# A change to a kernel

A Trainium2 kernel in Tile for eight cores. Each change is traced through the code before it is run; then its result is given, and at the end why.

## The inputs

From the reference program:

~~~python
kernel_name = 'mk_recurrent_d1_jaxref_r4_7fabcd'
_drawn_inputs = setup_float32
def setup_float32(seed: int=0):
    np.random.seed(seed)
    _w = jnp.asarray
    def _L0_attn_setup():
        import jax, jax.numpy as jnp
        import numpy as np
        B, S, D = (4, 512, 256)
        SCALE = 1.0 / np.sqrt(D)
        key = jax.random.key(0)
        k1, k2, k3 = jax.random.split(key, 3)
        x = jax.random.normal(k1, (B, S, D), dtype=jnp.float32)
        bound = 1.0 / np.sqrt(D)
        W_qk = jax.random.uniform(k2, (D, D), minval=-bound, maxval=bound, dtype=jnp.float32)
        W_v = jax.random.uniform(k3, (D, D), minval=-bound, maxval=bound, dtype=jnp.float32)
        alibi_slope = jnp.full((1,), 0.5, dtype=jnp.float32)
        return {'x': x, 'W_qk': W_qk, 'W_v': W_v, 'alibi_slope': alibi_slope}
    _L0_attn_in = _L0_attn_setup()
    def _L0_ffn_setup():
        import math
        import jax, jax.numpy as jnp
        import numpy as np
        B, S, D, F, E = (8, 512, 256, 1024, 8)
        CAPACITY_FACTOR = 1.0
        key = jax.random.key(0)
        k1, k2, k3, k4 = jax.random.split(key, 4)
        x = jax.random.normal(k1, (B, S, D), dtype=jnp.float32)
        Wr = jax.random.normal(k2, (D, E), dtype=jnp.float32) * (1.0 / math.sqrt(D))
        W1 = jax.random.normal(k3, (E, D, F), dtype=jnp.float32) * (1.0 / math.sqrt(D))
        W2 = jax.random.normal(k4, (E, F, D), dtype=jnp.float32) * (1.0 / math.sqrt(F))
        return {'x': x, 'Wr': Wr, 'W1': W1, 'W2': W2}
    _L0_ffn_in = _L0_ffn_setup()
    _d = {'L0_attn_x': _L0_attn_in['x'], 'L0_attn_W_qk': _L0_attn_in['W_qk'], 'L0_attn_W_v': _L0_attn_in['W_v'], 'L0_attn_alibi_slope': _L0_attn_in['alibi_slope'], 'L0_ffn_Wr': _L0_ffn_in['Wr'], 'L0_ffn_W1': _L0_ffn_in['W1'], 'L0_ffn_W2': _L0_ffn_in['W2']}
    _x0 = _d['L0_attn_x']
    _d['L0_attn_x'] = jax.random.normal(jax.random.fold_in(jax.random.key(0), 1), (2, 2048, 256), dtype=_x0.dtype)
    del _x0
    return _d
def setup_float32(seed=0):
    import zlib
    import numpy as np
    out = dict(_drawn_inputs(seed))
    spreads = {}
    factors = {'L0_attn_W_qk': 3.262}
    for name, (base, spread) in spreads.items():
        noise = np.random.default_rng([zlib.crc32(name.encode()), seed]).standard_normal(out[name].shape)
        drawn = base * np.exp(spread * noise) if base else spread * noise
        out[name] = jnp.asarray(drawn.astype(out[name].dtype))
    for name, factor in factors.items():
        out[name] = (out[name] * factor).astype(out[name].dtype)
    return out
def setup_inputs():
    return {k: jnp.asarray(v).astype(jnp.bfloat16) for k, v in setup_float32(0).items()}
~~~

## The kernel

This version passes the check below. Parts that the changes do not touch are left out, as marked.

~~~python
import numpy as np
import concourse.bass as bass
from concourse import mybir
from concourse.libnrt import PhysicalAddress
from concourse.replica_groups import logical_to_physical_core_id, get_dma_mask_from_physical
BF = mybir.dt.bfloat16
F32 = mybir.dt.float32
I32 = mybir.dt.int32
ALU = mybir.AluOpType
ACT = mybir.ActivationFunctionType
AX = mybir.AxisListType
ENG = mybir.EngineType
D = 256
F = 1024
E = 8
CAP = 512
EPS = 1e-5
PHASES = (0, 1, 3, 2)
BANKS = {'b': 3, 't': 2, 'm': 2}
DIRECT = (2,)
def input_shard_spec():
    ax = ("core_a", "core_b", "hbm")
    return {"L0_ffn_W1": (ax, None, None), "L0_ffn_W2": (ax, None, None)}
def _percore():
    t = np.zeros((8, 8), np.float32)
    for c in range(8):
        t[c, 0] = c - 8
        t[c, 1] = -128 * (c % 4)
        t[c, 2] = c // 4
        t[c, 3:7] = [16 * (c // 4) + 4 * j + c % 4 for j in range(4)]
    return t
ORDER = """
39g 11v 7t 13v 43g 9t 17v 8s 15v 10v 12v 14v 18v k2 19t 16v 20s 21s 23v 24v 25v 26v 27v 22v 28v 75v 29g 77s 31g 78g 76v 44v 41s 40g 42v k6 79t 80s 46v
129g 93v 47v k1 81t 48v 94v 49t 45v 50t 82s 103g 51v 52s 104v 105g 106s k2 83t 53v 54v 96g 97s 55t 95v 85t 57v 98v 111g 84s 107t 59v 109t 112v 86s
113g 56t 60v 108v 110s 61g 114v 99t 58v 120s 119v 101t 63v 244t 100s 67v 121g 64v 68v 71v 208t 102s 65g 245v 122s 115t 117t 72v 209v 116s 193t 69g
118s 145v 242t 194v 146s 246t 73g 243v 147t 123t 157s 206t 148v 247v 124s 158g 149t 169v 159t 151t 207v 150s 170g 125t 160v 152s 225t 181v 130v 126s
171t 161t 182v 172v 195v 132v 183t 131v 163t 133v 162s 210v 184v 87v 226v 196s 153t 164v 211s 185t 88v 154v 165t 197v 155g 186s 212v 89s 267s 90v 187t
166v 91v 173t 167g 188v 175t 174s 92v 198v 213v 189t 176s 177t 190s 191g 248t 178s 134t 179g 249v 199t 214t 200s 223t 135v 250v 215v 251s 136t 201t
224v 216t 127t 137v 217v 227t 138v 128v 218t 139v 141v 142v 140v 143v 219t 228v 254t 144v 220s 229v 256t 252v 268g 255v 230s 202t 257v 258t 203v 260t
259v 283g 204t 261v 221t 205s 253v 231v 233t 222v 235t 298g 234v 262t 236v 270s 271v 313g 232v 272v 263t 273v 285s 286v 287v 237t 264s 288v 300s 238v
265t 239t 266s 315s 301v 240t 302v 316v 303v 241s 317t 318v 319v
"""
class _Plan:
    def __init__(self):
        self.ops, self.writer, self.readers = [], {}, {}
    def __call__(self, engs, fn, r="", w="", dur=0.0, pre=0.0, lat=0.0, ps=None, bias=0.0):
        if isinstance(engs, str):
            engs = {engs: dur}
        r, w = r.split(), w.split()
        i = len(self.ops)
        deps = sorted({p for k in r for p in self.writer[k]})
        self.ops.append(dict(i=i, engs=engs, fn=fn, deps=deps, pre=pre, lat=lat, ps=ps, bias=bias, r=r, w=w))
        for k in r:
            self.readers.setdefault(k, []).append(i)
        for k in w:
            self.writer.setdefault(k, []).append(i)
            if k in ("rxq", "stq"):
                self.writer[k] = [i]
        return i
def kernel(tc, ins, outs):
    nc = tc.nc
    x, out = ins["L0_attn_x"], outs[0]
    xf = x[:, :, :].rearrange("b s d -> (b s) d")
    of = out[:, :, :].rearrange("b s d -> (b s) d")
    pid = nc.sync.partition_id()
    pcore = nc.inline_tensor(_percore(), name="pcore_tab")
    with (
        tc.sbuf_pool(name="sb", bufs=1) as sb,
        tc.tile_pool(name="dr", bufs=1, space=bass.MemoryType.DRAM) as dr,
        tc.psum_pool(name="pb", bufs=BANKS["b"]) as pb,
        tc.psum_pool(name="pt", bufs=BANKS["t"]) as pt,
        tc.psum_pool(name="pm", bufs=BANKS["m"]) as pm,
        tc.psum_pool(name="pw", bufs=1) as pw,
    ):
        V, S, G, T = nc.vector, nc.scalar, nc.gpsimd, nc.tensor
        eng_of = {"v": V, "s": S, "g": G, "t": T}
        tiles = {}
        def new(name, shape, dtype=F32):
            tiles[name] = sb.tile(shape, dtype, name=name)
            return tiles[name]
        def bank(tag, name, shape, dtype=F32):
            tiles[name] = {"b": pb, "t": pt, "m": pm}[tag].tile(shape, dtype, name=name, tag=tag)
            return tiles[name]
        st_own, em_own = new("st_own", [128, 8]), new("em_own", [128, 4])
        st_all, em_all = new("st_all", [128, 8, 8]), new("em_all", [128, 8, 4])
        fin = [new(f"fin{j}", [128, 8, D], BF) for j in range(4)]
        gbuf = dr.tile([4, 8, 128, D], BF, name="gbuf")
        def iota(t, pattern, mul):
            G.iota(t[:], pattern=pattern, base=0, channel_multiplier=mul, allow_small_or_imprecise_dtypes=True)
        pmi = new("pmi", [128, 128])
        iota(pmi, [[1, 128]], -1)
        iota8 = new("iota8", [128, 8])
# ... lines 93 to 97 left out
        ) as cc:
            sem_e, sem_g, sem_f, sem_s = cc.sems[0], cc.sems[1:5], cc.sems[5:10], cc.sems[10]
            with tc.manual_schedule(engines={ENG.PE, ENG.Activation, ENG.DVE, ENG.Pool}):
# ... lines 101 to 107 left out
                slb = new("slb", [128, 1], BF)
                S.dma_start(out=slb[:], in_=ins["L0_attn_alibi_slope"][:].unsqueeze(0).broadcast_to([128, 1]))
                for h in range(2):
                    nc.sync.dma_start(out=xo[h][:], in_=xv[bass.ds(bsel, 1), bass.ds(ksel, 1), :, 2 * h:2 * h + 2].rearrange("b k p j d -> (b k p) j d"))
                pc = new("pc", [128, 8])
                nc.sync.dma_start(out=pc[:], in_=pcore[bass.ds(pid, 1), :].broadcast_to([128, 8]))
                xb = [new(f"xb{c}", [128, 4, D], BF) for c in range(4)]
                xbs = xf[bass.ds(bsel * 2048, 2048), :].rearrange("(c t p) d -> c p t d", t=4, p=128)
# ... lines 116 to 119 left out
                w1s = ins["L0_ffn_W1"][0, :, :].rearrange("(a p) (h f) -> h p a f", p=128, h=2)
                for c in (1, 2):
                    nc.sync.dma_start(out=xb[c][:], in_=xbs[c])
                w2 = new("w2", [128, 8, D], BF)
                wv = new("wv", [128, 2, D], BF)
                warm = new("warm", [128, 512], BF)
                V.memset(warm[:], 0.0)
                wact = new("wact", [128, 2])
                V.memset(wact[:], 1.0)
                S.activation(out=wact[:, 0:1], in_=wact[:, 0:1], func=ACT.Ln)
                wp = pw.tile([128, 512], F32, name="wp")
                def keep_clock(n):
                    for _ in range(n):
                        T.matmul(wp[:], lhsT=warm[:, 0:128], rhs=warm[:], start=True, stop=True)
                iota32 = new("iota32", [32, 1])
                iota(iota32, [[0, 1]], 1)
                rel = new("rel", [128, 512])
                iota(rel, [[1, 512]], -1)
                offs = new("offs", [128, 4])
# ... lines 139 to 158 left out
                ident = new("ident", [128, 128], BF)
                V.tensor_scalar(out=ident[:], in0=pmi[:], scalar1=0.0, scalar2=None, op0=ALU.is_equal)
                cent = new("cent", [128, 128], BF)
                V.tensor_tensor(out=cent[:], in0=ident[:], in1=negj[:], op=ALU.add)
# ... lines 163 to 168 left out
                def centered(dst_ps, w, blk):
                    for a in range(2):
                        T.matmul(dst_ps, lhsT=(cent if a == blk else negj)[:], rhs=w[:, a, :], start=(a == 0), stop=(a == 1))
# ... lines 172 to 185 left out
                def released(key, at):
                    op("x" + key, None, w=key, dur=0.0, pre=0.0, lat=at)
                for k, at in (("xo0", 3.65), ("xo1", 4.05), ("pc", 4.25), ("wqk", 5.05), ("xb0", 5.8), ("xb1", 6.6), ("xb2", 7.4)):
                    released(k, at)
                def affine(e, out_, in_, scale, bias_):
                    if e == "s":
                        S.activation(out=out_, in_=in_, func=ACT.Identity, scale=scale, bias=bias_)
                    else:
                        eng_of[e].tensor_scalar(out=out_, in0=in_, scalar1=scale, scalar2=bias_, op0=ALU.mult, op1=ALU.add)
                def copy(e, out_, in_):
                    if e == "s":
                        S.copy(out_, in_)
                    else:
                        eng_of[e].tensor_copy(out_, in_)
                def evac(src, dst, r, w, shape_view, engs):
                    op(engs, lambda e: copy(e, shape_view(dst), tiles[src][:]), r=r, w=w)
                def transposes(name, src, n, r):
                    def fn(e):
                        ps = bank("t", name, [128, n, 128], BF)
                        for t in range(n):
                            T.transpose(ps[:, t, :], src(t), ident[:])
                    op("t", fn, r=r, w=name, dur=(0.107 if name.startswith("xops") else 0.066) * n, ps=("t", name))
                EV = {"v": 0.33, "s": 0.48}
                xoT = [new(f"xoT{h}", [128, 2, 2, 128], BF) for h in range(2)]
                mvo = new("mvo", [128, 4, 2])
                def stats(t):
                    st = new(f"st{t}", [128, 6])
                    def a(e):
                        V.bn_stats(out=st[:], in_=xown[t])
                    def b(e):
                        V.bn_aggr(out=mvo[:, t, :], in_=st[:])
                    op("v", a, r=f"xo{t // 2}", w=f"st{t}", dur=0.34)
                    op("v", b, r=f"st{t}", w="mvo", dur=0.07)
# ... lines 219 to 223 left out
                def logits(e):
                    lg = bank("m", "lg", [128, 4, E])
                    for j in range(4):
                        for i in range(4):
                            T.matmul(lg[:, j, :], lhsT=xoT[j // 2][:, i // 2, j % 2, :], rhs=(wrh, wrl)[i % 2][:, i // 2, :], start=(i == 0), stop=(i == 3))
                op("t", logits, r="xoT0 xoT1", w="lg", dur=0.52, ps=("m", "lg"))
                rso, nbo = st_own[:, 0:4], st_own[:, 4:8]
                lnv = new("lnv", [128, 4])
                op("s", lambda e: S.activation(out=lnv[:], in_=mvo[:, :, 1], func=ACT.Ln, bias=epsb[:]), r="mvo", w="lnv", dur=0.19)
                op("s", lambda e: S.activation(out=rso, in_=lnv[:], func=ACT.Exp, scale=-0.5), r="lnv", w="rso", dur=0.19)
                op("v", lambda e: V.scalar_tensor_tensor(out=nbo, in0=mvo[:, :, 0], scalar=-1.0, in1=rso, op0=ALU.mult, op1=ALU.mult), r="rso mvo", w="nbo", dur=0.07)
                lmx = new("lmx", [128, 4])
                cand = new("cand", [128, 4, E])
                op("v", lambda e: V.tensor_reduce(out=lmx[:], in_=tiles["lg"][:], axis=AX.X, op=ALU.max), r="lg", w="lmx", dur=0.1)
                for j in range(4):
                    def score_expert(e, j=j):
                        i = V.scalar_tensor_tensor(out=cand[:, j, :], in0=tiles["lg"][:, j, :], scalar=lmx[:, j:j + 1], in1=iota8[:], op0=ALU.is_equal, op1=ALU.mult)
                        if j == 0:
                            state["gate"] = i
                    op("v", score_expert, r="lg lmx", w=f"cand{j} cand", dur=0.07)
                state = {}
                def argmax(e):
                    state["em"] = V.tensor_reduce(out=em_own[:], in_=cand[:], axis=AX.X, op=ALU.min)
                op("v", argmax, r="cand", w="em", dur=0.1)
                def share(e, all_, own, sem):
                    inc = cc.remote_dma_broadcast_einops(all_[:], own[:], remote_sem=sem, repeat="R p f -> S p R f")
                    cc.wait_inc(sem, inc, acquire=[all_[:]])
                def share_experts(e):
                    share(e, em_all, em_own, sem_e)
                    def after(dma):
                        tc.add_manual_dep(dma.ins, state["gate"].ins.name, mybir.DependencyInfo(mybir.DependencyClass.Sync, mybir.DependencyReason.DATA), reason="load behind the exchange")
                    for h in range(2):
                        after(nc.sync.dma_start(out=w1[h][:], in_=w1s[h]))
                    after(nc.sync.dma_start(out=xb[3][:], in_=xbs[3]))
                    after(nc.sync.dma_start(out=wv[:], in_=ins["L0_attn_W_v"][:, :].rearrange("(a p) e -> p a e", p=128)))
                    after(nc.sync.dma_start(out=w2[:], in_=ins["L0_ffn_W2"][0, :, :].rearrange("(a p) d -> p a d", p=128)))
                op("g", lambda e: share(e, st_all, st_own, sem_s), r="nbo rso", w="sents", dur=0.05)
                op("d", None, r="sents", w="exs", pre=0.25, dur=0.14, lat=0.25)
                op("g", share_experts, r="em sents", w="sent", dur=0.05)
                op("d", None, r="sent", w="ex", pre=0.25, dur=0.14, lat=0.25)
                op("ug", None, r="cand0", w="ldok", dur=0.86)
                prev = "ldok ex"
                for k, t in (("w1_0", 0.8), ("w1_1", 0.8), ("xb3", 0.8), ("wv", 0.4), ("w2", 1.6)):
                    op("d", None, r=prev, w=k, pre=-0.17 if k == "w1_0" else -0.85, dur=t, lat=0.75)
                    prev = k
                bias = [new(f"bias{o}", [128, 512]) for o in range(4)]
                for o in range(4):
                    op({"s": 0.71, "v": 0.46, "g": 0.75}, lambda e, o=o: affine(e, bias[o][:], rel[:], slope[:], sloff[:, o:o + 1]), r="em" if o else "", w=f"bias{o}" if o else "braw")
                npc = new("npc", [128, 1])
                pen = new("pen", [128, 512])
                op("g", lambda e: G.tensor_scalar(out=npc[:], in0=pc[:, 1:2], scalar1=-1.0, scalar2=None, op0=ALU.mult), r="pc", w="npc", dur=0.17)
                op({"v": 0.4}, lambda e: eng_of[e].tensor_scalar(out=pen[:], in0=rel[:], scalar1=npc[:], scalar2=-1e30, op0=ALU.is_gt, op1=ALU.mult), r="npc em", w="pen")
                op({"v": 0.6, "g": 1.22}, lambda e: eng_of[e].tensor_tensor(out=bias[0][:], in0=bias[0][:], in1=pen[:], op=ALU.add), r="pen braw", w="bias0")
                em_v = em_all[:].rearrange("p (b k) j -> p b j k", b=2)
                dm = new("dm", [128, 32], BF)
                op("v", lambda e: V.tensor_scalar(out=m33[:, 1:33].rearrange("p (b j k) -> p b j k", b=2, j=4), in0=em_v, scalar1=pc[:, 0:1], scalar2=None, op0=ALU.is_equal), r="ex pc", w="m", dur=0.15)
                op("v", lambda e: V.tensor_tensor_scan(out=sc[:, 1:33], data0=ones32[:, 0:32], data1=m33[:, 1:33], initial=0.0, op0=ALU.mult, op1=ALU.add), r="m", w="sc", dur=0.12)
                op("v", lambda e: V.tensor_tensor(out=dm[:], in0=m33[:, 1:33], in1=m33[:, 0:32], op=ALU.subtract), r="m", w="dm", dur=0.09)
                def first_slot(e):
                    T.matmul(bank("b", "bps", [32, 1])[:], lhsT=sc[:, 0:32], rhs=ones[:], start=True, stop=True)
                def column_table(e):
                    ct = bank("b", "ct", [32, 129])
                    T.matmul(ct[:, 128:129], lhsT=m33[:, 0:32], rhs=ones[:], start=True, stop=True)
                    T.matmul(ct[:, 0:128], lhsT=dm[:], rhs=tri[:], start=True, stop=True)
                op("t", first_slot, r="sc", w="bps", dur=0.04, ps=("b", "bps"))
                op("t", column_table, r="m dm", w="ct", dur=0.12, ps=("b", "ct"))
                bnd = new("bnd", [32, 1])
                op("v", lambda e: V.tensor_copy(bnd[:], tiles["bps"][:]), r="bps", w="bnd", dur=0.07)
                op({"s": 0.16, "v": 0.14}, lambda e: copy(e, tab[:, 0:129], tiles["ct"][:]), r="ct", w="tab")
                ge = [new(f"ge{h}", [32, w_], BF) for h, w_ in ((0, 128), (1, 384))]
                for h, sl, d in ((0, slice(0, 128), 0.14), (1, slice(128, 512), 0.31)):
                    op("v", lambda e, h=h, sl=sl: V.tensor_scalar(out=ge[h][:], in0=iotas[:, sl], scalar1=bnd[:, 0:1], scalar2=None, op0=ALU.is_ge), r="bnd", w=f"ge{h}", dur=d)
                dv = {}
                def slots_0(e):
                    dps = bank("b", "dps0", [128, 1, 130])
                    T.matmul(dps[:, 0, :], lhsT=ge[0][:], rhs=tab[:], start=True, stop=True)
                def slots_1(e):
                    dps = bank("b", "dps1", [128, 3, 130])
                    for t in range(3):
                        T.matmul(dps[:, t, :], lhsT=ge[1][:, t * 128:(t + 1) * 128], rhs=tab[:], start=True, stop=True)
                op("t", slots_0, r="ge0 tab", w="dps0", dur=0.12, ps=("b", "dps0"))
                op("t", slots_1, r="ge1 tab", w="dps1", dur=0.3, ps=("b", "dps1"))
                idx = [new(f"idx{t}", [128, 1], I32) for t in range(4)]
                xe = [new(f"xe{t}", [128, D], BF) for t in range(4)]
                th = [new(f"th{h}", [128, 1 + 2 * h]) for h in range(2)]
                for h in range(2):
                    op("v", lambda e, h=h: V.tensor_tensor(out=th[h][:], in0=sidx[:, h:1 + 3 * h], in1=tiles[f"dps{h}"][:, :, 128], op=ALU.subtract), r=f"dps{h}", w=f"th{h}", dur=0.07)
                for t in range(4):
                    h, i = min(t, 1), max(t - 1, 0)
                    cnt, junk = new(f"cnt{t}", [128, 1]), new(f"junk{t}", [128, 127], BF)
                    op("v", lambda e, h=h, i=i, cnt=cnt, junk=junk: V.tensor_scalar(out=junk[:], in0=tiles[f"dps{h}"][:, i, 0:127], scalar1=th[h][:, i:i + 1], scalar2=0.0, op0=ALU.is_le, op1=ALU.add, accum_out=cnt[:]), r=f"th{h} dps{h}", w=f"cnt{t}", dur=0.26)
                    op("v", lambda e, h=h, i=i, t=t, cnt=cnt: V.scalar_tensor_tensor(out=idx[t][:], in0=tiles[f"dps{h}"][:, i, 129:130], scalar=128.0, in1=cnt[:], op0=ALU.mult, op1=ALU.add), r=f"cnt{t} dps{h}", w=f"idx{t}", dur=0.07)
                    op("g", lambda e, t=t: G.indirect_dma_start(out=xe[t][:], out_offset=None, in_=xf, in_offset=bass.IndirectOffsetOnAxis(ap=idx[t][:], axis=0)), r=f"idx{t}" + (f" xeq{t - 1}" if t else ""), w=f"xeq{t}", dur=0.96)
                    op("d", None, r=f"xeq{t}", w=f"xe{t}", pre=0.5, dur=0.19, lat=0.75)
                NO = {"v": 0.26, "s": 0.49, "g": 0.53}
                xno = new("xno", [128, 4, D], BF)
# ... lines 320 to 326 left out
                def query(a):
                    def fn(e):
                        ps = bank("b", f"qps{a}", [128, 512])
                        for kk in range(2):
                            T.matmul(ps[:], lhsT=wqk[:, kk, a * 128:(a + 1) * 128], rhs=xnoT[kk][:].rearrange("p t q -> p (t q)"), start=(kk == 0), stop=(kk == 1))
                    return fn
# ... lines 333 to 337 left out
                hsum, hinv = new("hsum", [128, 4]), new("hinv", [128, 4])
                op("v", lambda e: V.tensor_tensor(out=lsh[0][:], in0=tiles["lg"][:], in1=lmx[:].unsqueeze(2).broadcast_to([128, 4, E]), op=ALU.subtract), r="lg lmx", w="lsh0", dur=0.1)
                op("v", lambda e: V.tensor_tensor(out=lsh[1][:], in0=lsh[0][:], in1=rso.unsqueeze(2).broadcast_to([128, 4, E]), op=ALU.mult), r="lsh0 rso", w="lsh1", dur=0.1)
                op("s", lambda e: S.activation(out=lsh[2][:], in_=lsh[1][:], func=ACT.Exp), r="lsh1", w="lsh2", dur=0.12)
                op("v", lambda e: V.tensor_reduce(out=hsum[:], in_=lsh[2][:], axis=AX.X, op=ALU.add), r="lsh2", w="hsum", dur=0.1)
                op("v", lambda e: V.reciprocal(out=hinv[:], in_=hsum[:]), r="hsum", w="hinv", dur=0.09)
                op("v", lambda e: V.scalar_tensor_tensor(out=hp[:], in0=hinv[:], scalar=0.5, in1=rso, op0=ALU.mult, op1=ALU.mult), r="hinv rso", w="hp", dur=0.07)
                s2 = st_all[:].rearrange("p (b k) s -> p b k s", b=2)
                sdf, sst = new("sdf", [128, 4, 8]), new("sst", [128, 4, 8])
                op("v", lambda e: V.tensor_tensor(out=sdf[:], in0=s2[:, 1], in1=s2[:, 0], op=ALU.subtract), r="exs", w="sdf", dur=0.1)
                op("v", lambda e: V.scalar_tensor_tensor(out=sst[:], in0=sdf[:], scalar=pc[:, 2:3], in1=s2[:, 0], op0=ALU.mult, op1=ALU.add), r="sdf exs pc", w="sst", dur=0.16)
                xn = [new(f"xn{c}", [128, 4, D], BF) for c in range(4)]
                xnT = [[new(f"xnT{c}{a}", [128, 4, 128], BF) for a in range(2)] for c in range(4)]
# ... lines 351 to 356 left out
                        op(EV, lambda e, a=a, c=c, nm=nm: copy(e, xnT[c][a][:], tiles[nm][:]), r=nm, w=f"xnT{c}")
                wvT = new("wvT", [128, 2, D], BF)
                transposes("wvps", lambda i: wv[:, i % 2, (i // 2) * 128:(i // 2 + 1) * 128], 4, "wv")
                op(EV, lambda e: copy(e, wvT[:].rearrange("p a (b q) -> p (a b) q", b=2), tiles["wvps"][:]), r="wvps", w="wvT")
                emf, oh, oho = new("emf", [128, 32]), new("oh", [128, E, 32], BF), new("oho", [128, 4, E], BF)
                op({"v": 0.09, "g": 0.25}, lambda e: eng_of[e].tensor_copy(emf[:].rearrange("p (b j k) -> p b j k", b=2, j=4), em_v), r="ex", w="emf")
                op({"v": 0.34}, lambda e: V.tensor_tensor(out=oh[:], in0=emf[:].unsqueeze(1).broadcast_to([128, E, 32]), in1=iota8[:].unsqueeze(2).broadcast_to([128, E, 32]), op=ALU.is_equal), r="emf", w="oh")
                op({"v": 0.1}, lambda e: V.tensor_tensor(out=oho[:], in0=em_own[:].unsqueeze(2).broadcast_to([128, 4, E]), in1=iota8[:].unsqueeze(1).broadcast_to([128, 4, E]), op=ALU.is_equal), r="em", w="oho")
                before, e128 = new("before", [32, 4]), new("e128", [128, 4])
                op({"v": 0.07}, lambda e: V.tensor_scalar(out=before[:], in0=pc[0:32, 3:7], scalar1=iota32[:], scalar2=None, op0=ALU.is_gt), r="pc em", w="before")
                op({"v": 0.07}, lambda e: V.tensor_scalar(out=e128[:], in0=em_own[:], scalar1=128.0, scalar2=1024.0, op0=ALU.mult, op1=ALU.add), r="em", w="e128")
                def column_counts(e):
                    cps = bank("m", "cps", [32, E])
                    for q in range(E):
                        T.matmul(cps[:, q:q + 1], lhsT=oh[:, q, :], rhs=ones[:], start=True, stop=True)
                op("t", column_counts, r="oh", w="cps", dur=0.25, ps=("m", "cps"))
                ccol = new("ccol", [32, 4, E], BF)
                op({"v": 0.1}, lambda e: V.tensor_tensor(out=ccol[:], in0=tiles["cps"][:].unsqueeze(1).broadcast_to([32, 4, E]), in1=before[:].unsqueeze(2).broadcast_to([32, 4, E]), op=ALU.mult), r="cps before", w="ccol")
                def ranks(e):
                    rk = bank("m", "rk", [128, 4, E])
                    flat = rk[:].rearrange("p j e -> p (j e)")
                    T.matmul(flat, lhsT=strict[:], rhs=oho[:].rearrange("p j e -> p (j e)"), start=True, stop=False)
                    T.matmul(flat, lhsT=ones32[0:32, :], rhs=ccol[:].rearrange("p j e -> p (j e)"), start=False, stop=True)
                op("t", ranks, r="oho ccol", w="rk", dur=0.12, ps=("m", "rk"))
                rnb = new("rnb", [128, 4])
                rsel, rown, big, rnk, cidx = new("rsel", [128, 4, E]), new("rown", [128, 4]), new("big", [128, 4]), new("rnk", [128, 4]), new("cidx", [128, 4], I32)
                op("v", lambda e: V.tensor_tensor(out=rsel[:], in0=tiles["rk"][:], in1=oho[:], op=ALU.mult), r="rk oho", w="rsel", dur=0.1)
                op("v", lambda e: V.tensor_reduce(out=rown[:], in_=rsel[:], axis=AX.X, op=ALU.add), r="rsel", w="rown", dur=0.1)
                rint, rdiv = new("rint", [128, 4], I32), new("rdiv", [128, 4], I32)
                op("v", lambda e: V.tensor_copy(rint[:], rown[:]), r="rown", w="rint", dur=0.07)
                op("v", lambda e: V.tensor_scalar(out=rdiv[:], in0=rint[:], scalar1=384, scalar2=None, op0=ALU.bitwise_and), r="rint", w="rdiv", dur=0.07)
                op("v", lambda e: V.tensor_scalar(out=big[:], in0=rown[:], scalar1=float(CAP), scalar2=65536.0, op0=ALU.is_ge, op1=ALU.mult), r="rown", w="big", dur=0.07)
                op("v", lambda e: V.tensor_tensor(out=rnk[:], in0=rown[:], in1=e128[:], op=ALU.add), r="rown e128", w="rnk", dur=0.07)
                op("v", lambda e: V.tensor_tensor(out=rnb[:], in0=rnk[:], in1=big[:], op=ALU.add), r="rnk big", w="rnb", dur=0.07)
                op("v", lambda e: V.scalar_tensor_tensor(out=cidx[:], in0=rdiv[:], scalar=7.0, in1=rnb[:], op0=ALU.mult, op1=ALU.add), r="rdiv rnb", w="cidx", dur=0.07)
                gs = [new(f"gs{t}", [128, D], BF) for t in range(4)]
                xeT = [new(f"xeT{t}", [128, 2, 128], BF) for t in range(4)]
                hT = [[new(f"hT{t}{h}", [128, 4, 128], BF) for h in range(2)] for t in range(4)]
                def up(t, h):
                    def fn(e):
                        ps = bank("b", f"hps{t}{h}", [128, 4, 128])
                        for fb in range(4):
                            for a in range(2):
                                T.matmul(ps[:, fb, :], lhsT=w1[h][:, a, fb * 128:(fb + 1) * 128], rhs=xeT[t][:, a, :], start=(a == 0), stop=(a == 1))
                    return fn
                def relu(t, h):
                    def fn(e):
                        if e == "s":
                            S.activation(out=hT[t][h][:], in_=tiles[f"hps{t}{h}"][:], func=ACT.Relu)
                        else:
                            V.tensor_scalar(out=hT[t][h][:], in0=tiles[f"hps{t}{h}"][:], scalar1=0.0, scalar2=None, op0=ALU.max)
                    return fn
                def down(t):
                    def fn(e):
                        ps = bank("m", f"yps{t}", [128, D])
                        for fb in range(8):
                            T.matmul(ps[:], lhsT=hT[t][fb // 4][:, fb % 4, :], rhs=w2[:, fb, :], start=(fb == 0), stop=(fb == 7))
                    return fn
                def send(t):
                    def fn(e):
                        inc = cc.remote_dma_broadcast_einops(gbuf[t], gs[t][:], remote_sem=sem_g[t], repeat="R p f -> S R p f")
                        state[f"sent{t}"] = inc
                    return fn
                for t in range(4):
                    nmu, xec = new(f"nmu{t}", [128, 1]), new(f"xec{t}", [128, D], BF)
                    def mean(e, t=t, nmu=nmu, xec=xec):
                        if e == "s":
                            S.activation(out=xec[:], in_=xe[t][:], func=ACT.Copy, scale=-1.0 / 256.0, accum_out=nmu[:])
                        else:
                            eng_of[e].tensor_scalar(out=xec[:], in0=xe[t][:], scalar1=-1.0 / 256.0, scalar2=0.0, op0=ALU.mult, op1=ALU.add, accum_out=nmu[:])
                    def center(e, t=t, nmu=nmu, xec=xec):
                        if e == "s":
                            S.activation(out=xec[:], in_=xe[t][:], func=ACT.Identity, bias=nmu[:])
                        else:
                            eng_of[e].tensor_scalar(out=xec[:], in0=xe[t][:], scalar1=nmu[:], scalar2=None, op0=ALU.add)
                    op({"s": 0.45, "v": 0.33}, mean, r=f"xe{t}", w=f"nmu{t}")
                    op({"s": 0.45, "v": 0.2, "g": 0.45}, center, r=f"nmu{t} xe{t}", w=f"xec{t}")
                    transposes(f"xeps{t}", lambda a, xec=xec: xec[:, a * 128:(a + 1) * 128], 2, f"xec{t}")
                    op({"v": 0.2, "s": 0.35}, lambda e, t=t: copy(e, xeT[t][:], tiles[f"xeps{t}"][:]), r=f"xeps{t}", w=f"xeT{t}")
                    for h in range(2):
                        op("t", up(t, h), r=f"xeT{t} w1_{h}", w=f"hps{t}{h}", dur=0.53, ps=("b", f"hps{t}{h}"))
                        op({"s": 0.48, "v": 0.6}, relu(t, h), r=f"hps{t}{h}", w=f"hT{t}{h}")
                    op("t", down(t), r=f"hT{t}0 hT{t}1 w2", w=f"yps{t}", dur=1.05, ps=("m", f"yps{t}"))
                    op({"s": 0.26, "v": 0.34}, lambda e, t=t: copy(e, gs[t][:], tiles[f"yps{t}"][:]), r=f"yps{t}", w=f"gs{t}")
                    op("g", send(t), r=f"gs{t}", w=f"gsq{t}", dur=0.1)
                    op("d", None, r=f"gsq{t}", w=f"gr{t}", pre=0.25, dur=1.46, lat=0.2)
                def attend_out(j):
                    def project(e):
                        oT = state[f"oT{j}"]
                        ps = bank("m", f"spo{j}", [128, D])
                        for a in range(2):
                            T.matmul(ps[:], lhsT=oT[:, a, :], rhs=wvT[:, a, :], start=(a == 0), stop=(a == 1))
                    op("t", project, r=f"oT{j} wvT" + (f" gg{j}" if j in DIRECT else ""), w=f"spo{j}", dur=0.27, ps=("m", f"spo{j}"))
                sn = [new(f"sn{j}", [128, D], BF) for j in range(4)]
                for j in range(4):
# ... lines 452 to 457 left out
                    def score(c, j=j):
                        def fn(e):
                            ps = bank("b", f"sps{j}{c}", [128, 512])
                            for a in range(2):
                                T.matmul(ps[:], lhsT=qT[a][:, j * 128:(j + 1) * 128], rhs=xnT[c][a][:].rearrange("p t q -> p (t q)"), start=(a == 0), stop=(a == 1))
                        return fn
                    for c in range(nch):
                        op("t", score(c), r=f"qT0 qT1 xnT{c}", w=f"sps{j}{c}", dur=0.52, ps=("b", f"sps{j}{c}"))
                        op("v", lambda e, c=c, j=j, sbf=sbf, mx=mx: V.tensor_tensor_reduce(out=sbf[:, c, :], in0=tiles[f"sps{j}{c}"][:], in1=bias[j - c][:], scale=1.0, scalar=-3.0e38, op0=ALU.add, op1=ALU.max, accum_out=mx[:, c:c + 1]), r=f"sps{j}{c} bias{j - c}", w=f"sbf{j}", dur=0.61)
                    op("v", lambda e, mx=mx, nmx=nmx: V.tensor_reduce(out=nmx[:], in_=mx[:], axis=AX.X, op=ALU.max, negate=True), r=f"sbf{j}", w=f"nmx{j}", dur=0.07)
                    op("s", lambda e, p=p, sbf=sbf, nmx=nmx, l=l: S.activation(out=p[:].rearrange("p a b -> p (a b)"), in_=sbf[:].rearrange("p a b -> p (a b)"), func=ACT.Exp, bias=nmx[:], accum_out=l[:]), r=f"sbf{j} nmx{j}", w=f"p{j}", dur=0.29 + 0.425 * nch)
                    op("v", lambda e, rl=rl, l=l: V.reciprocal(out=rl[:], in_=l[:]), r=f"p{j}", w=f"rl{j}", dur=0.07)
                    op("v", lambda e, rl=rl, rlh=rlh, j=j: V.tensor_tensor(out=rlh[:], in0=rl[:], in1=hp[:, j:j + 1], op=ALU.mult), r=f"rl{j} hp", w=f"rlh{j}", dur=0.07)
                    for c in range(nch):
                        nm = f"pps{j}{c}"
                        transposes(nm, lambda b, p=p, c=c: p[:, 4 * c + b, :], 4, f"p{j}")
                        op(EV, lambda e, pT=pT, c=c, nm=nm: copy(e, pT[:, 4 * c:4 * c + 4, :], tiles[nm][:]), r=nm, w=f"pT{j}")
                    def values(a, j=j, nch=nch, pT=pT):
                        def fn(e):
                            ps = bank("m", f"ops{j}", [128, 2, 128]) if a == 0 else tiles[f"ops{j}"]
                            for kb in range(4 * nch):
                                T.matmul(ps[:, a, :], lhsT=xn[kb // 4][:, kb % 4, a * 128:(a + 1) * 128], rhs=pT[:, kb, :], start=(kb == 0), stop=(kb == 4 * nch - 1))
                        return fn
                    vr = f"pT{j} " + " ".join(f"xn{c}" for c in range(nch))
                    op("t", values(0), r=vr, w=f"opsa{j} ops{j}", dur=0.264 * nch, ps=("m", f"ops{j}"))
                    op("t", values(1), r=vr + f" opsa{j}", w=f"ops{j}", dur=0.264 * nch)
                    op({"s": 0.26, "v": 0.34}, lambda e, oT=oT, j=j: copy(e, oT[:], tiles[f"ops{j}"][:]), r=f"ops{j}", w=f"oT{j}")
                    state[f"oT{j}"] = oT
                    state[f"rlh{j}"] = rlh
                    if j not in DIRECT:
                        attend_out(j)
                        op({"s": 0.36, "v": 0.39}, lambda e, j=j, rlh=rlh: S.activation(out=sn[j][:], in_=tiles[f"spo{j}"][:], func=ACT.Copy, scale=rlh[:]) if e == "s" else V.tensor_scalar(out=sn[j][:], in0=tiles[f"spo{j}"][:], scalar1=rlh[:], scalar2=None, op0=ALU.mult), r=f"spo{j} rlh{j}", w=f"sn{j}")
                op("s", lambda e: S.activation(out=wact[:, 1:2], in_=wact[:, 1:2], func=ACT.Tanh), r="xe0 lsh2", w="tanhtab", dur=1.37)
                op.writer["rxq"] = op.writer["stq"] = []
                gflat = gbuf[:].rearrange("t r p d -> (t r p) d")
                def gather(j):
                    def fn(e):
                        if j == PHASES[0]:
                            for t in range(4):
                                cc.wait_inc(sem_g[t], state[f"sent{t}"], acquire=[gbuf[t]])
                        G.indirect_dma_start(out=gt[j][:], out_offset=None, in_=gflat, in_offset=bass.IndirectOffsetOnAxis(ap=cidx[:, j:j + 1], axis=0), oob_is_err=False)
                    return fn
                for i, j in enumerate(PHASES):
                    op("g", gather(j), r="gr0 gr1 gr2 gr3 cidx" + (f" gtq{PHASES[i - 1]}" if i else ""), w=f"gtq{j}", dur=0.96)
                    op("d", None, r=f"gtq{j}", w=f"gt{j}", pre=0.5, dur=0.19, lat=0.75)
                    thn, pr, pr2 = (new(f"{nm}{j}", [128, D], BF) for nm in ("thn", "pr", "prs"))
                    op("s", lambda e, j=j, thn=thn: S.activation(out=thn[:], in_=gt[j][:], func=ACT.Tanh, scale=hp[:, j:j + 1]), r=f"gt{j} hp tanhtab", w=f"thn{j}", dur=0.4)
                    if j in DIRECT:
                        op("v", lambda e, j=j, thn=thn, pr=pr: V.scalar_tensor_tensor(out=pr[:], in0=thn[:], scalar=1.0, in1=gt[j][:], op0=ALU.add, op1=ALU.mult), r=f"thn{j} gt{j}", w=f"gg{j}", dur=0.34)
                        attend_out(j)
                        op("v", lambda e, j=j, pr=pr, pr2=pr2: V.scalar_tensor_tensor(out=pr2[:], in0=tiles[f"spo{j}"][:], scalar=state[f"rlh{j}"][:], in1=pr[:], op0=ALU.mult, op1=ALU.mult), r=f"spo{j} rlh{j} gg{j}", w=f"prs{j}", dur=0.4)
                    else:
                        op("v", lambda e, j=j, pr=pr: V.tensor_tensor(out=pr[:], in0=sn[j][:], in1=gt[j][:], op=ALU.mult), r=f"sn{j} gt{j}", w=f"pr{j}", dur=0.2)
                        op("v", lambda e, thn=thn, pr=pr, pr2=pr2: V.scalar_tensor_tensor(out=pr2[:], in0=thn[:], scalar=1.0, in1=pr[:], op0=ALU.add, op1=ALU.mult), r=f"thn{j} pr{j}", w=f"prs{j}", dur=0.34)
                    op("v", lambda e, j=j, pr2=pr2: V.tensor_tensor(out=fin[j][:, 0, :], in0=pr2[:], in1=xown[j], op=ALU.add), r=f"prs{j}", w=f"fin{j}", dur=0.2)
                    op(f"u{j}", None, r=f"fin{j}", w=f"snd{j}", dur=0.25)
                    for q in range(2):
                        op("rx", None, r=f"snd{j} rxq", w=f"rxq rx{j}{q}", dur=0.6)
                        op(f"u{j}{q}", None, r=f"rx{j}{q}", w=f"iss{j}{q}", dur=0.7)
                        op("store", None, r=f"iss{j}{q} stq", w=f"stq st{j}{q}", dur=0.63)
                        op(f"e{j}{q}", None, r=f"st{j}{q}", w=f"end{j}{q}", dur=1.3)
                for tok in ORDER.split():
                    if tok[0] == "k":
                        keep_clock(int(tok[1:]))
                        continue
                    o = op.ops[int(tok[:-1])]
                    o["fn"](tok[-1])
            ov = of.rearrange("(b j k p) d -> j b p k d", b=2, j=4, k=4)
            def pieces(j):
                if j != PHASES[-1]:
                    return [(sem_f[j], slice(0, 128))]
                return [(sem_f[j], slice(0, 64)), (sem_f[4], slice(64, 128))]
            for arm in tc.SwitchCoreId([ENG.Pool, ENG.SP]):
                node = int(arm) // 128
                r = arm.logical % 8
                dst = logical_to_physical_core_id(arm.logical - r, node)
                if r == 0:
                    cc.wait_entry_barrier(synchronizes=[em_all[:]])
                    n = 0
                    for q in range(1, 8):
                        n += bin(get_dma_mask_from_physical(logical_to_physical_core_id(arm.logical + q, node), dst)).count("1")
                    for j in PHASES:
                        for sem, rows in pieces(j):
                            cc.wait_inc(sem, n, acquire=[fin[j][rows, 1:8]])
                            for b in range(2):
                                nc.sync.dma_start(out=ov[j, b][rows], in_=fin[j][rows, 4 * b:4 * b + 4, :])
                else:
                    pa = PhysicalAddress.from_phys(dst, node_id=node)
                    mask = get_dma_mask_from_physical(arm.pa.phys, dst)
                    for j in PHASES:
                        for sem, rows in pieces(j):
                            cc.remote_dma(fin[j][rows, r, :], fin[j][rows, 0, :], remote_sem=sem, pid=pa.pnc, routing_id=pa.rid, dma_engine_mask=mask)
~~~

## The check

Each version is built for the chip and then run in the instruction-level simulator with its race detector on. The run must end, and the outputs must be finite and agree with the reference within bounds. A version can fail by a data race, a semaphore race, a deadlock, NaN or inf, wrong values, a read of memory that it has not written, or a refusal by the build. The simulator fills memory that was never written with NaN and refuses most reads of bytes that still belong to an earlier tile. Tile gives a tile its slot at its first write; tiles of one tag take their slots in the order in which the code first writes them, while other ready work may be reordered; a deadlock over slots is found when the kernel is built.

## Change 1, to the kernel above

~~~diff
--- before.py
+++ after.py
@@ -15,9 +15,9 @@
 E = 8
 CAP = 512
 EPS = 1e-5
-PHASES = (0, 1, 3, 2)
+PHASES = (0, 2, 3, 1)
 BANKS = {'b': 3, 't': 2, 'm': 2}
-DIRECT = (2,)
+DIRECT = (1, 3)
 def input_shard_spec():
     ax = ("core_a", "core_b", "hbm")
     return {"L0_ffn_W1": (ax, None, None), "L0_ffn_W2": (ax, None, None)}
@@ -30,15 +30,15 @@
         t[c, 3:7] = [16 * (c // 4) + 4 * j + c % 4 for j in range(4)]
     return t
 ORDER = """
-39g 11v 7t 13v 43g 9t 17v 8s 15v 10v 12v 14v 18v k2 19t 16v 20s 21s 23v 24v 25v 26v 27v 22v 28v 75v 29g 77s 31g 78g 76v 44v 41s 40g 42v k6 79t 80s 46v
-129g 93v 47v k1 81t 48v 94v 49t 45v 50t 82s 103g 51v 52s 104v 105g 106s k2 83t 53v 54v 96g 97s 55t 95v 85t 57v 98v 111g 84s 107t 59v 109t 112v 86s
-113g 56t 60v 108v 110s 61g 114v 99t 58v 120s 119v 101t 63v 244t 100s 67v 121g 64v 68v 71v 208t 102s 65g 245v 122s 115t 117t 72v 209v 116s 193t 69g
-118s 145v 242t 194v 146s 246t 73g 243v 147t 123t 157s 206t 148v 247v 124s 158g 149t 169v 159t 151t 207v 150s 170g 125t 160v 152s 225t 181v 130v 126s
-171t 161t 182v 172v 195v 132v 183t 131v 163t 133v 162s 210v 184v 87v 226v 196s 153t 164v 211s 185t 88v 154v 165t 197v 155g 186s 212v 89s 267s 90v 187t
-166v 91v 173t 167g 188v 175t 174s 92v 198v 213v 189t 176s 177t 190s 191g 248t 178s 134t 179g 249v 199t 214t 200s 223t 135v 250v 215v 251s 136t 201t
-224v 216t 127t 137v 217v 227t 138v 128v 218t 139v 141v 142v 140v 143v 219t 228v 254t 144v 220s 229v 256t 252v 268g 255v 230s 202t 257v 258t 203v 260t
-259v 283g 204t 261v 221t 205s 253v 231v 233t 222v 235t 298g 234v 262t 236v 270s 271v 313g 232v 272v 263t 273v 285s 286v 287v 237t 264s 288v 300s 238v
-265t 239t 266s 315s 301v 240t 302v 316v 303v 241s 317t 318v 319v
+37g 11v 7t 13v 9t 17v 8s 41g 15v 10v 12v 18v 16v k2 19t 14v 20s 21s 23v 24v 22v 85v 25v 27g 73s 76v 75g 26v 74v 38s 29g 40g 42v k5 79t 91v 77t 43v 80s
+39g 44v 78s 92v 45v 127g 46v 101s 109v k3 47t 110g 83t 104v 111s 49v 102v 48t 112g 81t 52v 50s 84s 95g 103v 115t 51v 82s 105t 96v 93g 53t 116v 54t
+106s 55v 94v 113t 117g 119s 57v 107t 56v 114v 118g 263s 58v 61v k1 244t 59g 69v 62v 65v 99t 70v 223t 108v 100s 66v 63g 245v 97t 120s 242t 224v 98s
+221t 67g 243v 121t 143s 123t 222v 240t 122s 71g 144v 219t 124s 241v 155s 145t 191t 146v 156s 220v 147t 167s 192v 157t 149t 168s 158v 148s 125t 179v
+150v 169t 161t 180s 170v 126s 159t 129v 225v 128v 162s 173t 193v 160v 171t 174s 130v 181t 194s 151t 172v 182v 226s 86v 195v 185t 152v 163t 131v 153g
+186v 87s 227v 88v 132t 164s 183t 165g 197t 184s 175t 89v 198v 133v 90v 228v 196v 134t 246t 176s 135v 136v 177g 187t 137v 139v 247v 140v 138v 248v 141v
+199t 249s 188v 200t 142v 231t 189g 201v 233t 232v 206t 234v 229t 207v 202t 230s 204t 203v 256t 250v 205v 235t 264g 257s 251v 208v 258t 254t 279g 236t
+255v 209s 259v 294g 237v 252t 238t 253v 266s 212t 267v 239s 260t 210v 268v 213s 211v 282v 281s 269v 310g 261t 283v 296s 284v 214t 297v 262s 215v 298t
+216t 299v 217t 312s 300v 313v 218s 314t 315v 316v
 """
 class _Plan:
     def __init__(self):
@@ -126,7 +126,7 @@
                 V.memset(warm[:], 0.0)
                 wact = new("wact", [128, 2])
                 V.memset(wact[:], 1.0)
-                S.activation(out=wact[:, 0:1], in_=wact[:, 0:1], func=ACT.Ln)
+                S.preload_act_table_set("natural_log_exp_and_others")
                 wp = pw.tile([128, 512], F32, name="wp")
                 def keep_clock(n):
                     for _ in range(n):
@@ -235,12 +235,11 @@
                 lmx = new("lmx", [128, 4])
                 cand = new("cand", [128, 4, E])
                 op("v", lambda e: V.tensor_reduce(out=lmx[:], in_=tiles["lg"][:], axis=AX.X, op=ALU.max), r="lg", w="lmx", dur=0.1)
-                for j in range(4):
-                    def score_expert(e, j=j):
-                        i = V.scalar_tensor_tensor(out=cand[:, j, :], in0=tiles["lg"][:, j, :], scalar=lmx[:, j:j + 1], in1=iota8[:], op0=ALU.is_equal, op1=ALU.mult)
-                        if j == 0:
-                            state["gate"] = i
-                    op("v", score_expert, r="lg lmx", w=f"cand{j} cand", dur=0.07)
+                ceq = new("ceq", [128, 4, E])
+                op("v", lambda e: V.tensor_tensor(out=ceq[:], in0=tiles["lg"][:], in1=lmx[:].unsqueeze(2).broadcast_to([128, 4, E]), op=ALU.is_equal), r="lg lmx", w="ceq", dur=0.1)
+                def score_expert(e):
+                    state["gate"] = V.tensor_tensor(out=cand[:], in0=ceq[:], in1=iota8[:].unsqueeze(1).broadcast_to([128, 4, E]), op=ALU.mult)
+                op("v", score_expert, r="ceq", w="cand", dur=0.1)
                 state = {}
                 def argmax(e):
                     state["em"] = V.tensor_reduce(out=em_own[:], in_=cand[:], axis=AX.X, op=ALU.min)
@@ -261,7 +260,7 @@
                 op("d", None, r="sents", w="exs", pre=0.25, dur=0.14, lat=0.25)
                 op("g", share_experts, r="em sents", w="sent", dur=0.05)
                 op("d", None, r="sent", w="ex", pre=0.25, dur=0.14, lat=0.25)
-                op("ug", None, r="cand0", w="ldok", dur=0.86)
+                op("ug", None, r="cand", w="ldok", dur=0.86)
                 prev = "ldok ex"
                 for k, t in (("w1_0", 0.8), ("w1_1", 0.8), ("xb3", 0.8), ("wv", 0.4), ("w2", 1.6)):
                     op("d", None, r=prev, w=k, pre=-0.17 if k == "w1_0" else -0.85, dur=t, lat=0.75)
@@ -291,7 +290,7 @@
                 op("v", lambda e: V.tensor_copy(bnd[:], tiles["bps"][:]), r="bps", w="bnd", dur=0.07)
                 op({"s": 0.16, "v": 0.14}, lambda e: copy(e, tab[:, 0:129], tiles["ct"][:]), r="ct", w="tab")
                 ge = [new(f"ge{h}", [32, w_], BF) for h, w_ in ((0, 128), (1, 384))]
-                for h, sl, d in ((0, slice(0, 128), 0.14), (1, slice(128, 512), 0.31)):
+                for h, sl, d in ((0, slice(0, 128), 0.2), (1, slice(128, 512), 0.33)):
                     op("v", lambda e, h=h, sl=sl: V.tensor_scalar(out=ge[h][:], in0=iotas[:, sl], scalar1=bnd[:, 0:1], scalar2=None, op0=ALU.is_ge), r="bnd", w=f"ge{h}", dur=d)
                 dv = {}
                 def slots_0(e):
@@ -363,7 +362,7 @@
                 op({"v": 0.34}, lambda e: V.tensor_tensor(out=oh[:], in0=emf[:].unsqueeze(1).broadcast_to([128, E, 32]), in1=iota8[:].unsqueeze(2).broadcast_to([128, E, 32]), op=ALU.is_equal), r="emf", w="oh")
                 op({"v": 0.1}, lambda e: V.tensor_tensor(out=oho[:], in0=em_own[:].unsqueeze(2).broadcast_to([128, 4, E]), in1=iota8[:].unsqueeze(1).broadcast_to([128, 4, E]), op=ALU.is_equal), r="em", w="oho")
                 before, e128 = new("before", [32, 4]), new("e128", [128, 4])
-                op({"v": 0.07}, lambda e: V.tensor_scalar(out=before[:], in0=pc[0:32, 3:7], scalar1=iota32[:], scalar2=None, op0=ALU.is_gt), r="pc em", w="before")
+                op({"v": 0.13}, lambda e: V.tensor_scalar(out=before[:], in0=pc[0:32, 3:7], scalar1=iota32[:], scalar2=None, op0=ALU.is_gt), r="pc em", w="before")
                 op({"v": 0.07}, lambda e: V.tensor_scalar(out=e128[:], in0=em_own[:], scalar1=128.0, scalar2=1024.0, op0=ALU.mult, op1=ALU.add), r="em", w="e128")
                 def column_counts(e):
                     cps = bank("m", "cps", [32, E])
@@ -429,8 +428,8 @@
                             S.activation(out=xec[:], in_=xe[t][:], func=ACT.Identity, bias=nmu[:])
                         else:
                             eng_of[e].tensor_scalar(out=xec[:], in0=xe[t][:], scalar1=nmu[:], scalar2=None, op0=ALU.add)
-                    op({"s": 0.45, "v": 0.33}, mean, r=f"xe{t}", w=f"nmu{t}")
-                    op({"s": 0.45, "v": 0.2, "g": 0.45}, center, r=f"nmu{t} xe{t}", w=f"xec{t}")
+                    op({"s": 0.4, "v": 0.2}, mean, r=f"xe{t}", w=f"nmu{t}")
+                    op({"s": 0.4, "v": 0.2, "g": 0.9}, center, r=f"nmu{t} xe{t}", w=f"xec{t}")
                     transposes(f"xeps{t}", lambda a, xec=xec: xec[:, a * 128:(a + 1) * 128], 2, f"xec{t}")
                     op({"v": 0.2, "s": 0.35}, lambda e, t=t: copy(e, xeT[t][:], tiles[f"xeps{t}"][:]), r=f"xeps{t}", w=f"xeT{t}")
                     for h in range(2):
@@ -487,7 +486,7 @@
                     if j not in DIRECT:
                         attend_out(j)
                         op({"s": 0.36, "v": 0.39}, lambda e, j=j, rlh=rlh: S.activation(out=sn[j][:], in_=tiles[f"spo{j}"][:], func=ACT.Copy, scale=rlh[:]) if e == "s" else V.tensor_scalar(out=sn[j][:], in0=tiles[f"spo{j}"][:], scalar1=rlh[:], scalar2=None, op0=ALU.mult), r=f"spo{j} rlh{j}", w=f"sn{j}")
-                op("s", lambda e: S.activation(out=wact[:, 1:2], in_=wact[:, 1:2], func=ACT.Tanh), r="xe0 lsh2", w="tanhtab", dur=1.37)
+                op("s", lambda e: S.activation(out=wact[:, 1:2], in_=wact[:, 1:2], func=ACT.Tanh), r="xn0 lnv", w="tanhtab", dur=1.37)
                 op.writer["rxq"] = op.writer["stq"] = []
                 gflat = gbuf[:].rearrange("t r p d -> (t r p) d")
                 def gather(j):
~~~

### Trace

1. The hunks in order.
 - `PHASES` becomes (0, 2, 3, 1) and `DIRECT` becomes (1, 3). They touch `gt`, `fin`, `sn`, `spo`, `sem_f`, and the stores and sends of the arms.
 - `ORDER` is a new issue list with new op numbers. It touches the order of first writes in PSUM tags b (3), t (2) and m (2).
 - `S.preload_act_table_set("natural_log_exp_and_others")` replaces an Ln on `wact[:, 0:1]`.
 - Four `cand` ops become `ceq` [128,4,8] fp32 and one `cand` op. `state["gate"]` moves to it, and `ldok` reads `cand`.
 - Model durations change for `ge`, `before`, `mean` and `center`.
 - `tanhtab` reads keys `xn0 lnv` instead of `xe0 lsh2`.

2. Op numbers. Do the tokens name the intended ops? Seven `released` ops are 0-6, and the passing list gives 7-10 as own-tile transposes and copies. Stats are 11-18, logits 19, lnv/rso/nbo/lmx 20-23. Now ceq is 24, cand 25, argmax 26, the shares 27 and 29, bias 37-40, npc/pen/add 41-43, m/sc/dm 44-46. The cand hunk shifts everything after it by -2. The tail loses two ops and gains one for the extra DIRECT phase, net -1, so the old last op 319 becomes 316. The list ends `316v`. Phases start at 264, 279, 294 and 310; a direct phase has 16 ops, so 294+16=310. The engine letters fit: `298t` and `314t` are projections, `297v` and `313v` are `gg`. This closes.

3. Head of the list. Is a read traced before its write? `12v 18v 16v k2 19t 14v 20s` puts all four `bn_aggr` before lnv. `23v 24v 22v 85v 25v 27g` gives lmx before ceq, ceq before cand, and nbo/rso before the share. `26v` precedes `29g`, so `em_own` and `state["gate"]` exist when `share_experts` runs. `state = {}` stands below `score_expert`, but the function body runs only in the ORDER loop. The own normalisations 73-76 all precede `79t` and `77t`. Closed by the order.

4. New operands. `ceq` is a tensor_tensor of `lg` (PSUM) with `lmx` broadcast from SBUF: one PSUM input, as VectorE permits. `cand` multiplies two SBUF tensors, all from partition 0, into SBUF. Each element is the equality flag times the iota8 value, exactly what the fused op computed, and every one of the 32 columns is written before the min. The load gate now waits for the only cand op. Closed.

5. Tag b, three slots. First writes: bps, qps1, ct, qps0 (needs `49v`, traced earlier), dps0 (`50s`), dps1 (`84s`), sps32 by 244 (`82s`), sps22 by 223. The last takes the slot of dps0, whose readers are 55, 57 and 58, all earlier. Then 242 takes dps1, whose readers 56, 61, 69, 62, 65, 70 and 66 all stand before `242t`. 221 needs `245v`, 240 needs `224v`, 219 needs `243v`, 191 needs `222v`, 147 needs `241v`, 149 needs `220v`, 161 needs `192v`, 159 needs `148s`, 173 needs `150v`, 171 needs `162s`, 185 needs `160v`, 183 needs `174s`, 246 needs `172v`, 206 needs `186v`, 204 needs `184s`. Each release is traced before the taker. No cycle in b.

6. Tag m, two slots: lg, yps0 (151), yps1 (163, needs readers of lg: 23, 24, 85), cps (132, needs `152v`), yps2 (175, `164s`), rk (134, `133v`), yps3 (187, `176s`), ops0 (199, `135v`), spo0 (202, `188v`), ops2 (235, `201v`), spo2 (238, `203v`), ops3 (260, `237v`), spo3 (298, `239s`), ops1 (216, `262s`), spo1 (314, `299v`). The last is tight: `298t 216t 299v 217t 312s 300v 313v 218s 314t` has 299v before 314t, and 299v depends on 298t and 297v only. No cycle.

7. Tag t, two slots: 7, 9, 79 (`8s`), 77 (`10v`), 115 (`80s`), 105 (`78s`), 113 (`116v`), 107 (`106s`), 99 (`114v`), 97 (`108v`), 121 (`100s`), 123 (`98s`), 145 (`122s`), 157 (`124s`), 125 (`146v`), 169 (`158v`), 181 (`126s`), 197 (`170v`), 231 (`182v`), 233 (`198v`), 229 (`232v`), 256 (`234v`), 258 (`230s`), 254 (`257s`), 252 (`259v`), 212 (`255v`), 214 (`253v`). All are earlier. With the single `wp` bank the total stays at 8.

8. Middle and tail data order. `133v` reads `before` from `130v`, earlier. `138v` follows `137v`; `142v` follows 138 and 141, and precedes `264g`. `90v` (hp) precedes `196v`, `228v` and `211v`. `126s` (wvT) precedes every projection. In `282v 281s 269v 310g 261t 283v`, 282 is `pr` of phase 2, which needs `sn[2]` (`239s`) and `gt[2]` (`279g`); thn (281) is read only by 283. For j=3, `262s` writes oT3 before `298t`, and `297v` follows `296s`. For j=1, 213 and 215 precede `216t`, and `218s` precedes `314t`. No read precedes its writer.

9. Accumulation. Could an interleaved group lose bits? `values(0)` and `values(1)` of one j share a bank, and each closes its loop before the next starts: 235 ends before 236. The second `start` clears bits, not the data, by the Trainium skill's PSUM page, and the first half is not accumulated further. Closed.

10. DIRECT algebra. For j in (1, 3), `pr = (thn+1)*gt` and then `prs = spo*rlh*pr`; the other path is `(spo*rlh)*gt*(thn+1)`. The product is the same apart from bf16 rounding points. `sn[1]` and `sn[3]` have no reader left, since only the non-direct branch reads `sn[j]`. `spo` is the one PSUM input of 299 and 315.

11. Phases, sends and semaphores. `gather` waits on `sem_g` when `j == PHASES[0]`, still 0, and 264 is the first gather on Pool; sends 153, 165, 177, 189 all precede it. So each core sends before waiting. Sender and receiver arms both iterate `PHASES` and call the same `pieces`. j=1 now splits into `sem_f[1]` for rows 0-63 and `sem_f[4]` for rows 64-127; j=2 uses `sem_f[2]` whole. Each semaphore has one row set and one wait of `n`, so no other phase can meet it.

12. Activation tables. Does removing the Ln or moving Tanh run a function under the wrong set? The removed Ln wrote only `wact[:, 0:1]`, which nothing printed reads; Tanh reads column 1, covered by `V.memset(wact[:], 1.0)`. The Trainium skill's ScalarE page lists the named set as holding exp and ln, and says a compiler pass puts a load before each activation that needs one. `263s` stands after Ln at `20s`; later Exps (87, 194, 226, 249, 209) and Tanhs share `exp_and_others`. A poor placement costs time, not values. The page does not document the preload call itself; its argument is a real set name and it touches no memory.

13. Model keys and durations. `xn0` is already read through `vr`, `lnv` and `ceq` have writers, and the only printed reader of `cand0` was changed. Durations do not enter the instructions. Closed.

14. Weighing. No fault is found. The riskiest access is the spo1 bank at 314, closed by `299v` tracing ahead of `314t`. The remaining doubt is the builder's acceptance of the preload call and the left-out lines. The forecast is that the version passes.

Verdict before the run: it passes the check (chance of passing: 90 in 100).

### Result

The version passed the check.

## Why change 1 passed

A near version read memory that it had not written, or went out of bounds:

~~~text
concourse.bass_interp.WorkerFailure: Worker process crashed during simulation: 2 (exit code 1), 5 (exit code 1), 7 (exit code 1)
Worker 2 raised RuntimeError: Attempt to read data for sbuf tensor fin0_117 (id: 8) accessed memory that's uninitialized
(The other workers' errors are in this exception's `raised`, and on stderr.)
~~~

From that version to this one:

~~~diff
--- before.py
+++ after.py
@@ -16,7 +16,7 @@
 CAP = 512
 EPS = 1e-5
-PHASES = (0, 1, 2, 3)
-BANKS = {"b": 3, "t": 2, "m": 2}
-DIRECT = (2, 3)
+PHASES = (0, 2, 3, 1)
+BANKS = {'b': 3, 't': 2, 'm': 2}
+DIRECT = (1, 3)
 def input_shard_spec():
     ax = ("core_a", "core_b", "hbm")
@@ -31,4 +31,13 @@
     return t
 ORDER = """
+37g 11v 7t 13v 9t 17v 8s 41g 15v 10v 12v 18v 16v k2 19t 14v 20s 21s 23v 24v 22v 85v 25v 27g 73s 76v 75g 26v 74v 38s 29g 40g 42v k5 79t 91v 77t 43v 80s
+39g 44v 78s 92v 45v 127g 46v 101s 109v k3 47t 110g 83t 104v 111s 49v 102v 48t 112g 81t 52v 50s 84s 95g 103v 115t 51v 82s 105t 96v 93g 53t 116v 54t
+106s 55v 94v 113t 117g 119s 57v 107t 56v 114v 118g 263s 58v 61v k1 244t 59g 69v 62v 65v 99t 70v 223t 108v 100s 66v 63g 245v 97t 120s 242t 224v 98s
+221t 67g 243v 121t 143s 123t 222v 240t 122s 71g 144v 219t 124s 241v 155s 145t 191t 146v 156s 220v 147t 167s 192v 157t 149t 168s 158v 148s 125t 179v
+150v 169t 161t 180s 170v 126s 159t 129v 225v 128v 162s 173t 193v 160v 171t 174s 130v 181t 194s 151t 172v 182v 226s 86v 195v 185t 152v 163t 131v 153g
+186v 87s 227v 88v 132t 164s 183t 165g 197t 184s 175t 89v 198v 133v 90v 228v 196v 134t 246t 176s 135v 136v 177g 187t 137v 139v 247v 140v 138v 248v 141v
+199t 249s 188v 200t 142v 231t 189g 201v 233t 232v 206t 234v 229t 207v 202t 230s 204t 203v 256t 250v 205v 235t 264g 257s 251v 208v 258t 254t 279g 236t
+255v 209s 259v 294g 237v 252t 238t 253v 266s 212t 267v 239s 260t 210v 268v 213s 211v 282v 281s 269v 310g 261t 283v 296s 284v 214t 297v 262s 215v 298t
+216t 299v 217t 312s 300v 313v 218s 314t 315v 316v
 """
 class _Plan:
@@ -49,6 +58,4 @@
                 self.writer[k] = [i]
         return i
-    def order(self, free, bufs):
-        return []
 def kernel(tc, ins, outs):
     nc = tc.nc
@@ -509,5 +516,4 @@
                         op("store", None, r=f"iss{j}{q} stq", w=f"stq st{j}{q}", dur=0.63)
                         op(f"e{j}{q}", None, r=f"st{j}{q}", w=f"end{j}{q}", dur=1.3)
-                op.order({"t": 4.0, "v": 3.6, "s": 3.6, "g": 3.1, "d": 6.0}, BANKS)
                 for tok in ORDER.split():
                     if tok[0] == "k":
~~~

The place most easily broken is the rewritten `ORDER`. `_Plan.__call__` only records ops, and their functions run solely in `for tok in ORDER.split()`, through `o["fn"](tok[-1])`. This comes from the code. A missing token, or one shifted by a wrong renumbering, would leave a buffer unwritten or read too early.

The count holds. The `cand` hunk removes two ops, and one more direct phase removes one net, so 319 becomes 316. The tokens `269v`, `284v`, `300v` and `316v` are the adds that write column 0 of `fin[0]`, `fin[2]`, `fin[3]` and `fin[1]`. Each slot of tags b, t and m has its last reader traced before the next first write; the last reuse is `299v` before `314t`, and `262s` before `216t` stands closer still.

The near version has an empty `ORDER`, so the loop runs no trip and no recorded function is issued. The code after the loop is still emitted, and an arm with `r` other than 0 sends `fin[j][rows, 0, :]`, starting with j = 0. The message reports an uninitialized read of `fin0_117`. It does not name the reading instruction; likely it is that `cc.remote_dma`. The token `269v` prevents this read here, and the other three adds do so for the other phases.

The trace in hindsight. The forecast was right. Steps 2, 5, 6, 7 and 8 decided it: the renumbering recounts, and every slot release precedes its taker.

One statement is false. Step 6 says "299v depends on 298t and 297v only". Op 299 also declares `rlh3`, written by op 251; `251v` stands earlier in `ORDER`, so the slot order holds. Step 11 is loose where it lets `gather` wait on `sem_g`: `cc.wait_inc` only declares the count and holds no engine, and it is the later read of `gbuf` by the gather that waits. That read stands behind the four sends, so the conclusion holds.

Step 12 rested on a guess about the undocumented preload call. The pass settles that the build accepts it and that the simulated values are within bounds; chip behaviour is not run. Lines left out, such as the own-tile normalisations, were not examined, and the pass covers them only in the simulator.

To carry over. When a kernel records ops and issues them from a token list, recount the op numbers after each added or removed op, then check that every buffer read after the loop has its writer's token in the list.
